# A change to a kernel

A Trainium2 kernel in raw Bass. Each change is traced through the code before it is run; then its result is given, and at the end why.

## The inputs

From the reference program:

~~~python
kernel_name = 'mk_recurrent_d2_jaxref_r4_91b905'
~~~

The reference program's inputs, by name, type and shape:

~~~text
L0_attn_x: float32 [4, 2048, 256]
L0_attn_w_qkv: float32 [768, 256]
L0_attn_w_out: float32 [256, 256]
L0_attn_b_out: float32 [256]
L0_ffn_gate_w: float32 [16, 256]
L0_ffn_We1: float32 [16, 127, 256]
L0_ffn_be1: float32 [16, 127]
L0_ffn_We3: float32 [16, 127, 256]
L0_ffn_be3: float32 [16, 127]
L0_ffn_We2: float32 [16, 255, 128]
L0_ffn_be2: float32 [16, 255]
L0_ffn_Ws1: float32 [255, 256]
L0_ffn_bs1: float32 [255]
L0_ffn_Ws3: float32 [255, 256]
L0_ffn_bs3: float32 [255]
L0_ffn_Ws2: float32 [255, 256]
L0_ffn_bs2: float32 [255]
L1_attn_W_q: float32 [256, 256]
L1_attn_W_k: float32 [256, 256]
L1_attn_W_v: float32 [256, 256]
L1_attn_W_o: float32 [256, 256]
L1_attn_gn_weight: float32 [256]
L1_attn_gn_bias: float32 [256]
L1_ffn_w_gate: float32 [704, 256]
L1_ffn_w_up: float32 [704, 256]
L1_ffn_w_down: float32 [256, 704]
~~~

## The kernel

This version passes the check below. Parts that the changes do not touch are left out, as marked.

~~~python
# ... lines 1 to 4 stand in the diff
ALU = mybir.AluOpType
ACT = mybir.ActivationFunctionType
AX = mybir.AxisListType.X
F32, F16, BF16, I32 = mybir.dt.float32, mybir.dt.float16, mybir.dt.bfloat16, mybir.dt.int32
P = 128
D = 256
C = D // P
BATCH, SEQ = 4, 2048
TOK = BATCH * SEQ
TILES = TOK // P
TB = SEQ // P
G = 4
GROUPS = TILES // G
H, DH = 16, 16
E, TOPK = 16, 2
INTER = 127
SINTER = 255
# ... lines 22 to 26 left out
FF = 704
FFC = -(-FF // P)
BLK = 16
SUB = 64
SUBS = P // SUB
RC = SUBS * C * SUB
CW = C * 2 * DH
Y_SCALE, ST_SCALE = 2.0 ** -4, 2.0 ** -8
WS = 64.0
EPS_LN, EPS_T, EPS_DEN, EPS_GN = 1e-5, 1e-6, 1e-6, 1e-5
LAG = 2
EXPERT_TILES = 2
# ... lines 39 to 42 left out
PACK = {}
# ... lines 44 to 48 left out
PACKQ = {"q": (0, D), "out": (D, D)}
# ... lines 50 to 52 left out
BIAS = {"e": (0, E * EB), "s13": (E * EB, 2 * SINTER), "s2": (E * EB + 2 * SINTER, OUTW),
# ... lines 54 to 57 left out
PACK1 = {}
_at = 0
for _name, _n in (("kv", 2 * D), ("q", D), ("out", D)):
    PACK1[_name] = (_at, _n)
    _at += _n
PACK1W = _at
GUW = C * 2 * 2 * FF
LATE = GUW + (2 * FF // P + FFC) * D
class Tile:
    def __init__(self, n, slot, pair, slot4=None):
        self.n, self.slot, self.pair, self.slot4 = n, slot, pair, slot4
def done4(t):
    return t.n + 5
def done(t):
    return t.n + (LAG + 1)
def prev(t):
    return t.n + LAG
def free(t):
    return t.n + 1
def landed(t):
    return 16 * t.pair + 16
def slot_free(t):
    return 16 * t.pair
def pipeline(eng, count, stages, slots=LAG, head=None):
# ... lines 82 to 84 left out
        for skew, stage in stages:
# ... lines 86 to 97 left out
        step(None, s)
def unrolled(count, stages, slots=LAG):
    depth = max(skew for skew, _ in stages)
    for s in range(count + depth):
# ... lines 102 to 107 stand in the diff
        self.nc, self.name, self.used = nc, name, []
        self.callback(self.clear)
    def clear(self):
        if self.used:
            self.nc.clear_and_free_semaphores(self.used)
            self.nc.all_engine_barrier()
    def sb(self, name, shape, dt=F32):
        return self.enter_context(self.nc.sbuf_tensor(f"{self.name}_{name}", shape, dt))
    def sem(self, name):
        self.used.append(self.nc.alloc_semaphore(name=f"{self.name}_{name}"))
        return self.used[-1]
    def sems(self, names):
        return [self.sem(n) for n in names.split()]
    def slot_sems(self, name):
        return [self.sem(f"{name}{u}") for u in range(LAG)]
def prime(eng, *sems):
    for s in sems:
        eng.sem_inc(s, LAG)
def through(eng, passed):
    eng.sem_inc(passed, 1)
# ... lines 128 to 133 left out
class SplitWeights:
    def __init__(self, ph, loads, jobs, stages=None):
        self.loads, self.jobs = loads, jobs
        self.stages = stages or [ph.sb(f"stage{n}", list(src.shape)) for n, (src, _, _) in enumerate(jobs)]
        self.landed_at = [ph.sem(f"stage{n}") for n in range(len(jobs))]
        self.const, self.hi, self.lo = ph.sems("wconst whi wlo")
    def sp_load(self, sp):
        for stage, ready, (src, _, _) in zip(self.stages, self.landed_at, self.jobs):
            sp.dma_start(stage[:], src).then_inc(ready, 16)
        for dst, src in self.loads:
            sp.dma_start(dst, src).then_inc(self.const, 16)
    def wait_constants(self, eng):
        eng.wait_ge(self.const, 16 * len(self.loads))
    def act_split(self, act):
        for stage, ready, (_, hi, _) in zip(self.stages, self.landed_at, self.jobs):
            act.wait_ge(ready, 16)
            act.activation(hi, stage[:], ACT.Copy, scale=WS).then_inc(self.hi, 1)
    def dve_split(self, dve):
        for n, (stage, (_, hi, lo)) in enumerate(zip(self.stages, self.jobs)):
            dve.wait_ge(self.hi, n + 1)
            dve.scalar_tensor_tensor(lo, stage[:], WS, hi, ALU.mult, ALU.subtract).then_inc(self.lo, 1)
    def wait_split(self, eng):
        eng.wait_ge(self.lo, len(self.jobs))
def as_float32(xT):
    return xT[:].rearrange("p t c m -> p t (c m)").bitcast(F32)
def token_groups(ap):
# ... lines 160 to 269 stand in the diff
    def __init__(self, ph, name, width, scale, work=None, rstep=None):
        self.width, self.blocks, self.scale_out = width, width // BLK, scale
        sb = lambda n, w, dt=F32: ph.sb(f"{name}_{n}", [P, LAG, w], dt)
        self.amax, self.step = sb("amax", self.blocks + 1), sb("step", self.blocks + 1)
        self.val = sb("val", width)
        self.big = sb("big", width, BF16)
        if rstep is None:
            own = sb("rstep", self.blocks)
            rstep = [own[:, u] for u in range(LAG)]
        self.rstep = rstep
        self.own_work = work is not None
        self.work = [self.val[:, u] if work is None else work[u % len(work)] for u in range(LAG)]
        self.work_free = prev if self.own_work and len(work) == 1 else free
        (self.am, self.st, self.rs, self.v, self.mg, self.up, self.q, self.xq, self.hi, self.lo, self.filled) = (
            ph.sem(f"{name}_{n}") for n in "amax step rstep v magic up q xq hi lo filled".split())
    def b3(self, a):
        return a.rearrange("p (b r) -> p b r", r=BLK)
    def wide(self, a):
        return a.unsqueeze(2).to_broadcast([P, self.blocks, BLK])
    def prime_act(self, act):
        prime(act, self.hi, self.mg)
    def prime_dve(self, dve):
        prime(dve, self.am, self.st, self.rs, self.v, self.up, self.q, self.xq)
        dve.memset(self.amax[:], 0.0).then_inc(self.filled, 1)
        dve.wait_ge(self.filled, 1)
    def prime_low(self, eng):
        prime(eng, self.lo)
    def dve_amax(self, dve, t, src):
        dve.tensor_reduce(self.amax[:, t.slot, 0:self.blocks], self.b3(src), AX, ALU.max,
                          apply_absolute_value=True).then_inc(self.am, 1)
    def dve_step(self, dve, t):
        u = t.slot
        dve.wait_ge(self.am, done(t))
        dve.tensor_scalar(self.step[:, u], self.amax[:, u], 1 / 6, 1e-12, ALU.mult, ALU.max).then_inc(self.st, 1)
    def dve_reciprocal(self, dve, t):
        u = t.slot
        dve.wait_ge(self.st, done(t))
        dve.reciprocal(self.rstep[u], self.step[:, u, 0:self.blocks]).then_inc(self.rs, 1)
# ... lines 308 to 316 left out
    def act_magic(self, act, t):
        u = t.slot
        act.wait_ge(self.v, done(t))
        act.wait_ge(self.q, free(t))
        act.activation(self.big[:, u], self.work[u], ACT.Abs, scale=self.MAGIC).then_inc(self.mg, 1)
    def dve_round(self, dve, t):
        u = t.slot
        dve.wait_ge(self.mg, done(t))
        dve.scalar_tensor_tensor(self.work[u], self.big[:, u], self.LEAST, self.work[u],
                                 ALU.max, ALU.subtract).then_inc(self.up, 1)
    def dve_grid(self, dve, t):
        u = t.slot
        dve.wait_ge(self.up, done(t))
        dve.scalar_tensor_tensor(self.work[u], self.big[:, u], self.LEAST, self.work[u],
                                 ALU.max, ALU.subtract).then_inc(self.q, 1)
    def dve_value(self, dve, t):
# ... lines 333 to 336 left out
        dve.tensor_tensor(self.b3(self.val[:, u]), self.b3(self.work[u]), self.wide(self.step[:, u, 0:self.blocks]),
                          ALU.mult).then_inc(self.xq, 1)
    def act_hi(self, act, t, out):
        act.wait_ge(self.xq, done(t))
        act.activation(out, self.shaped(t, out), ACT.Copy, scale=self.scale_out).then_inc(self.hi, 1)
    def low(self, eng, t, hi, lo):
        eng.wait_ge(self.hi, done(t))
        if self.scale_out == 1:
            eng.tensor_tensor(lo, self.shaped(t, hi), hi, ALU.subtract).then_inc(self.lo, 1)
        else:
            eng.scalar_tensor_tensor(lo, self.shaped(t, hi), self.scale_out, hi, ALU.mult, ALU.subtract).then_inc(self.lo, 1)
    def shaped(self, t, like):
        v = self.val[:, t.slot]
# ... lines 350 to 355 stand in the diff
    STEPS = GU_STEPS + DN_TILES
    WIN = 2
    def __init__(self, ph, ps, w_dram, ident, GU, DN):
        self.w_dram, self.ident = w_dram, ident
        self.win = ph.sb("win", [P, self.WIN, FF])
# ... lines 361 to 363 left out
        self.fq = Quant(ph, "fq", FF, WS)
        self.s_win = [ph.sem(f"win{n}") for n in range(self.STEPS)]
        self.s_turn, self.s_evac = ph.sems("wturn wevac")
        self.bank = ps[:, 7, :].bitcast(F16)
        self.groups = []
        for part in range(2):
# ... lines 370 to 374 left out
        both = 2 * FF // P
        for at, src, cs in ((0, self.dn_hi, range(0, 4)), (4, self.dn_hi, range(4, 8)), (8, self.dn_hi, range(8, both)),
                            (both, self.dn_lo, range(0, 3)), (both + 3, self.dn_lo, range(3, FFC))):
# ... lines 378 to 385 left out
    def sp_load(self, sp, n):
        if n >= self.WIN:
            sp.wait_ge(self.fq.v, LAG + n - self.WIN + 1)
        sp.dma_start(self.win[:, n % self.WIN], self.w_dram[:, n * FF:(n + 1) * FF]).then_inc(self.s_win[n], 16)
# ... lines 390 to 401 left out
    def dve_round(self, dve, n):
        t = self.tile(n)
        self.fq.dve_round(dve, t)
        self.fq.dve_grid(dve, t)
        self.fq.dve_value(dve, t)
    def dve_low(self, dve, n):
        self.fq.low(dve, self.tile(n), self.part16(n, 0), self.part16(n, 1))
    def act_magic(self, act, n):
        self.fq.act_magic(act, self.tile(n))
    def act_hi(self, act, n):
# ... lines 412 to 417 left out
    def pe_turn(self, pe, n):
        pe.wait_ge(self.fq.lo, LAG + (self.GU_STEPS if n < self.gu_groups else self.STEPS))
        if n:
            pe.wait_ge(self.s_evac, n)
        for k, tile in enumerate(self.groups[n][1]):
            ins = pe.transpose(self.bank[:, k * P:(k + 1) * P], tile, self.ident[:])
        ins.then_inc(self.s_turn, 1)
    def act_evacuate(self, act, n):
        dst, tiles = self.groups[n]
        act.wait_ge(self.s_turn, n + 1)
        src = self.bank[:, 0:len(tiles) * P]
# ... lines 429 to 472 stand in the diff
                            ins = split3(pe, bank, (x[:, c], x[:, C + c]), (GU[:, c, 0, cols], GU[:, c, 1, cols]),
                                         c == 0, c == C - 1)
# ... lines 475 to 543 stand in the diff
    EARLY = 3 * TILES // 4
    with Phase(nc, "front") as ph:
        weights = SplitWeights(ph, loads, jobs)
        xin = ph.sb("xin", [P, 4, G, D])
        stats = ph.sb("stats", [P, LAG, G, 6])
        mv = ph.sb("mv", [P, LAG, G, 2])
        ve, away, rstd, shift = (ph.sb(n, [P, LAG, G]) for n in ("ve", "away", "rstd", "shift"))
        xn = ph.sb("xn", [P, LAG, G, D])
        x16 = ph.sb("x16", [P, 4, G, 2 * D], F16)
# ... lines 553 to 559 left out
        m1, m2, a, b, w1, w2 = (ph.sb(n, [P, TILES]) for n in ("m1", "m2", "a", "b", "w1", "w2"))
# ... lines 561 to 567 left out
        s_xin, s_store = ([ph.sem(f"{n}{u}") for u in range(4)] for n in ("xin", "store"))
# ... lines 569 to 577 left out
        block = ph.enter_context(nc.Block())
        x_groups = token_groups(x_dram)
        half = lambda t, h: xT_all[:, t.n * G + 2 * h:t.n * G + 2 * h + 2].rearrange("p k c m -> p (k c m)")
# ... lines 581 to 584 left out
            def load(t):
                if t.n >= 4:
                    sp.wait_ge(s_xn, t.n - 3)
                sp.dma_start(xin[:, t.n % 4], x_groups[t.n]).then_inc(s_xin[t.n % 4], 16)
# ... lines 589 to 626 left out
            def part_lo(t):
                pool.wait_ge(s_hi, t.n + 1)
                pool.tensor_tensor(x16[:, t.n % 4, :, D:2 * D], xn[:, t.slot], x16[:, t.n % 4, :, 0:D],
                                   ALU.subtract).then_inc(s_lo, 1)
# ... lines 631 to 672 left out
            def weights_hi(t):
                if t.n == 1:
                    weights.act_split(act)
# ... lines 676 to 721 left out
            def statistics(t):
                dve.wait_ge(s_xin[t.n % 4], 16 * (t.n // 4) + 16)
                for k in range(G):
                    ins = dve.bn_stats(stats[:, t.slot, k], xin[:, t.n % 4, k])
                ins.then_inc(s_stats, 1)
# ... lines 727 to 839 left out
        th = ph.sb("th", [P, LAG, SINTER])
        u1 = ph.sb("u1", [P, LAG, SINTER])
        rows = late[:, LAG * 2 * D * 2 + 4 * 2 * D:LAG * 2 * D * 2 + 4 * 2 * D + 4 * 2 * D * 2].bitcast(F32).rearrange(
            "p (u k d) -> p u k d", u=4, k=2)
# ... lines 844 to 846 left out
        hT = ph.sb("hT", [P, 4, 2 * C, P], F16)
        x16 = late[:, LAG * 2 * D * 2:LAG * 2 * D * 2 + 4 * 2 * D].rearrange("p (u k) -> p u k", u=4)
# ... lines 849 to 855 left out
        s_hT, s_x16, s_scat = ([ph.sem(f"{n}{u}") for u in range(4)] for n in ("hT", "x16", "scat"))
# ... lines 857 to 866 left out
        block = ph.enter_context(nc.Block())
# ... lines 868 to 873 left out
            def turn(t):
                sp.wait_ge(s_hlo, done(t))
                if t.n >= 4:
                    sp.wait_ge(s_z, t.n - 4 + LAG + 1)
                sp.dma_start_transpose(hT[:, t.n % 4], hs16[:, t.n % 4].rearrange("p k d -> p (k d)")
                                       ).then_inc(s_hT[t.n % 4], 16)
# ... lines 880 to 1050 left out
    up, width, U = 2 * INTER, INTER + 1, EXPERT_TILES
# ... lines 1052 to 1055 left out
        th, u1 = ph.sb("th", [P, LAG, U, INTER]), ph.sb("u1", [P, LAG, U, INTER])
        rows = late[:, 0:4 * 2 * U * D * 2].bitcast(F32).rearrange("p (u j k d) -> p u j k d", u=4, j=2, k=U)
# ... lines 1058 to 1060 left out
        hT = ph.sb("hT", [P, 4, 2, U, P], F16)
# ... lines 1062 to 1068 left out
        s_store, s_hT = ([ph.sem(f"{n}{u}") for u in range(4)] for n in ("store", "hT"))
        hp = [ps[:, 2 + u, 0:U * up].rearrange("p (k n) -> p k n", k=U) for u in range(LAG)]
        op = [ps[:, 5 + u, 0:U * OUTW].rearrange("p (k n) -> p k n", k=U) for u in range(LAG)]
        block = ph.enter_context(nc.Block())
# ... lines 1073 to 1223 left out
def phase_attend_combine(nc, ps, xT_all, wq, B_out, ones2, ident, kvm16, x_dram, w_fp4, GU, DN, z_dram, rows_dram,
                         w_lo, w_hi, pos_lo, pos_hi, x1_dram):
    U, ROWS, SECOND, OUTS = 2, 6, 2, 3
# ... lines 1227 to 1229 left out
        q16 = ph.sb("q16", [P, LAG, 2, C, N], F16)
# ... lines 1231 to 1240 left out
        ops = [ps[:, 4 + u, :].rearrange("p (k d) -> p k d", k=U) for u in range(OUTS)]
        y, ob = ph.sb("y", [P, ROWS, G, D]), ph.sb("ob", [P, SECOND, G, D])
        xin, zin = ph.sb("xin", [P, LAG, G, D]), ph.sb("zin", [P, LAG, G, D])
# ... lines 1244 to 1254 left out
        weights = WeightRounding(ph, ps, w_fp4, ident, GU, DN)
# ... lines 1256 to 1263 left out
        block = ph.enter_context(nc.Block())
# ... lines 1265 to 1287 left out
            def turn(t):
                sp.wait_ge(s_ohi, done(t))
                sp.wait_ge(s_olo, done(t))
                sp.wait_ge(s_out, free(t))
                sp.dma_start_transpose(oT[:, t.slot].rearrange("p k c m -> p (k c) m"),
                                       o16[:, t.slot].rearrange("p k a d -> p (k a d)")).then_inc(s_oT[t.slot], 16)
# ... lines 1294 to 1580 left out
def phase_retention(nc, ps, xT_all, w1, tables, ident, ystat, yT_all, late):
    parity, causal, kdecay, qdecay, sdecay, keep_state = tables
    DIAG, U = 2 * D + DH, 3
    with Phase(nc, "ret") as ph:
# ... lines 1585 to 1592 left out
        q16 = ph.sb("q16", [P, U, 2, C, P], F16)
# ... lines 1594 to 1606 left out
        turned = ps[:, 7, D:2 * D].bitcast(F16)
        block = ph.enter_context(nc.Block())
# ... lines 1609 to 1833 left out
        def _(pool):
# ... lines 1835 to 1849 left out
            def states_lo(t):
                u = t.slot4
                pool.wait_ge(s_sthi, after(t))
                pool.tensor_tensor(st16[:, u, 1], state[:, u], st16[:, u, 0], ALU.subtract).then_inc(s_stlo, 1)
            pipeline(pool, TILES, [(4, states_lo), (2, keys_lo), (3, queries_lo), (4, scores_lo)], 3)
def phase_output(nc, ps, ystat, gn, blocks32, mhalf, yT_all, w1, x1_dram, g1_all, out_dram, late):
    BC, ROWS, TURNED = BATCH * C, 6, 3
    with Phase(nc, "out") as ph:
        agg = ph.sb("agg", [P, BC, 2])
        m, d, e, ve, rstd = (ph.sb(n, [P, BC]) for n in "m d e ve rstd".split())
# ... lines 1860 to 1866 stand in the diff
        ops = [ps[:, 2 * u:2 * u + 2, :].rearrange("p b (k d) -> p (b k) d", d=D) for u in range(TURNED)]
        block = ph.enter_context(nc.Block())
        @block.sync
        def _(sp):
            def load(t):
                if t.n >= ROWS:
                    sp.wait_ge(s_store[t.n % ROWS], 16 * (t.n // ROWS))
                sp.dma_start(x1[:, t.n % ROWS], token_groups(x1_dram)[t.n]).then_inc(s_in[t.n % ROWS], 16)
            def store(t):
                sp.wait_ge(s_sum, t.n + 1)
                sp.dma_start(token_groups(out_dram)[t.n], x1[:, t.n % ROWS]).then_inc(s_store[t.n % ROWS], 16)
# ... lines 1878 to 1881 left out
        def _(pe):
# ... lines 1883 to 1886 left out
            def project(t):
# ... lines 1888 to 1899 left out
        def _(dve):
# ... lines 1901 to 1916 left out
            dve.tensor_scalar(ve[:], ps[:, 7, 0:BC], EPS_GN, None, ALU.add).then_inc(s_ve, 1)
            dve.wait_ge(s_rstd, 1)
            a, off = affine[:, 0], affine[:, 1]
            wide = lambda k: gn[:, k].unsqueeze(1).to_broadcast([P, BATCH, C])
            flat = lambda v: v.rearrange("p (b c) -> p b c", c=C)
            step(dve.tensor_tensor(flat(a), flat(rstd[:]), wide(0), ALU.mult))
            step(dve.tensor_tensor(d[:], ps[:, 6, 0:BC], a, ALU.mult))
            dve.tensor_tensor(flat(off), wide(1), flat(d[:]), ALU.subtract).then_inc(s_affine, 1)
# ... lines 1925 to 1935 stand in the diff
            act.wait_ge(s_affine, 1)
            def normalise(t):
                u, b = t.n % TURNED, t.n // (TB // G)
                if t.n >= TURNED:
                    act.wait_ge(s_lo, t.n - TURNED + 1)
                    act.wait_ge(s_o, t.n - TURNED + 1)
                for c in range(C):
                    ins = act.activation(yn[:, u, c], yT_all[:, t.n * G:(t.n + 1) * G, c], ACT.Identity,
                                         scale=affine[:, 0, b * C + c:b * C + c + 1], bias=affine[:, 1, b * C + c:b * C + c + 1])
# ... lines 1945 to 1949 left out
        def _(pool):
            pool.wait_ge(s_ve, 1)
            pool.tensor_tensor(rstd[:], ve[:], mhalf[:, 0:BC], ALU.pow).then_inc(s_rstd, 1)
            def part_lo(t):
# ... lines 1954 to 1959 left out
def program(nc, a):
    scratch = lambda n, shape, dt=F32: nc.dram_tensor(n, shape, dt, kind="Internal").ap()
    x16_dram = scratch("x16_dram", [TOK, 2 * D], F16)
    slots_dram = scratch("slots_dram", [SLOT_TILES * P, 2 * D], F16)
    z_dram, x1_dram = (scratch(n, [TOK, D]) for n in ("z_dram", "x1_dram"))
    rows_dram = scratch("rows_dram", [SLOT_TILES * P, D])
    b_dram = scratch("b_dram", [2, 1, BIASW], F16)
    with Phase(nc, "all") as keep:
        ps = keep.enter_context(nc.psum_tensor("ps", [P, 8, 512], F32))
        ident = keep.sb("ident", [P, P], F16)
        ones2 = keep.sb("ones2", [P, P], F16)
        mhalf = keep.sb("mhalf", [P, 2 * G])
        xT_all = keep.sb("xT_all", [P, TILES, 2 * C, P], F16)
        blocks2 = keep.sb("blocks2", [P, C * P])
        blocks = blocks2[:, 0:P]
        mhalf8 = keep.sb("mhalf8", [P, BATCH * C])
        late = keep.sb("late", [P, LATE], F16)
        GU = late[:, 0:GUW].rearrange("p (c k n) -> p c k n", c=C, k=2)
        DN = late[:, GUW:LATE].rearrange("p (c d) -> p c d", d=D)
        with Phase(nc, "moe0") as keep0:
# ... lines 1980 to 1984 left out
            with Phase(nc, "l0") as l0:
# ... lines 1986 to 1991 left out
                with Phase(nc, "l0moe") as l0moe:
# ... lines 1993 to 2020 left out
                    with Phase(nc, "moe") as moe:
# ... lines 2022 to 2024 left out
                        phase_experts(nc, ps, E16, B16, ones2, mhalf[:, G:2 * G].rearrange("p (k u) -> p k u", k=2),
                                      tile_expert, slots_dram, rows_dram, late, kv_sum, kvm16, blocks, heads)
                phase_attend_combine(nc, ps, xT_all, wq, B_out, ones2, ident, kvm16, a["x"], a["w_fp4"], GU, DN, z_dram,
                                     rows_dram, w_lo, w_hi, pos_lo, pos_hi, x1_dram)
        layer1(nc, a, ps, ident, mhalf, mhalf8, blocks2, xT_all, x1_dram, GU, DN, late)
# ... lines 2030 to 2057 stand in the diff
    chunks = lambda w: w.reshape(-1, P, w.shape[1])
    wqkv = np.asarray(i["L0_attn_w_qkv"])
    out = {"x": np.asarray(i["L0_attn_x"]).reshape(TOK, D)}
    out["w_pack0"] = chunks(np.concatenate([
        T("L0_ffn_gate_w"), wqkv[D:3 * D].T, T("L0_ffn_Ws1"), T("L0_ffn_Ws3"), T("L0_ffn_Ws2")], axis=1))
# ... lines 2063 to 2079 left out
    out["c_parity"] = np.tile(p // DH % 2 == np.arange(2), (1, 1)).astype(f)
    causal = (dist[None, :] >= dist[:, None]) * (ST_SCALE * np.ones((SUB, SUB)))
    out["c_causal"] = np.tile(causal, (2, RC // SUB)).astype(f)
    out["c_kdecay"] = np.tile((np.repeat(gamma, DH)[None] ** -dist[:, None].astype(float)) / WS, (2, 1)).astype(f)
    per_row = np.repeat(gamma, DH).reshape(C, P).T
    qd = per_row[:, :, None] ** dist * (Y_SCALE / ST_SCALE / np.sqrt(DH) / WS)
    out["c_qdecay"] = np.tile(qd, (1, 1, SUBS)).astype(f)
# ... lines 2087 to 2089 left out
    out["c_keep"] = np.tile(1.0 - ending, (P, 1)).astype(f)
# ... lines 2091 to 2116 left out
~~~

## The check

Each version is built for the chip and then run in the instruction-level simulator with its race detector on. The run must end, and the outputs must be finite and agree with the reference within bounds. A version can fail by a data race, a semaphore race, a deadlock, NaN or inf, wrong values, a read of memory that it has not written, or a refusal by the build. The simulator fills memory that was never written with NaN and refuses most reads of bytes that still belong to an earlier tile.

## Change 1, to the kernel above

~~~diff
--- before.py
+++ after.py
@@ -1,4 +1,5 @@
 from contextlib import ExitStack
+import math
 import numpy as np
 import concourse.bass as bass
 from concourse import mybir
@@ -102,6 +103,13 @@
         for skew, stage in stages:
             if 0 <= s - skew < count:
                 stage(Tile(s - skew, (s - skew) % LAG, (s - skew) // LAG, (s - skew) % slots))
+def pair_of(t):
+    return Tile(t.n // 2, t.slot4 // 2, t.n // 4)
+def even(stage):
+    def run(t):
+        if t.slot4 % 2 == 0:
+            stage(pair_of(t))
+    return run
 class Phase(ExitStack):
     def __init__(self, nc, name):
         super().__init__()
@@ -160,110 +168,6 @@
     return ap.rearrange("(g k p) d -> g p k d", k=G, p=P)
 def token_tiles(ap):
     return ap.rearrange("(t p) d -> t p d", p=P)
-def phase_norm_fp4(nc, ps, x_dram, mhalf, xT_all, xq_T):
-    with Phase(nc, "normB") as ph:
-        xin = ph.sb("xin", [P, 4, G, D])
-        stats = ph.sb("stats", [P, LAG, G, 6])
-        mv = ph.sb("mv", [P, LAG, G, 2])
-        ve, away, rstd, shift = (ph.sb(n, [P, LAG, G]) for n in ("ve", "away", "rstd", "shift"))
-        xn = ph.sb("xn", [P, LAG, G, D])
-        x16 = ph.sb("x16", [P, LAG, G, 2 * D], F16)
-        q16 = ph.sb("q16", [P, LAG, G, 2 * D], F16)
-        fq = Quant(ph, "fq", G * D, 1.0,
-                   work=[ps[:, 2 * u:2 * u + 2, :].rearrange("p b k -> p (b k)") for u in range(LAG)],
-                   rstep=[ps[:, 4, u * 64:(u + 1) * 64] for u in range(LAG)])
-        s_turn, s_qturn = (ph.slot_sems(n) for n in ("turn", "qturn"))
-        s_xin = [ph.sem(f"xin{n}") for n in range(4)]
-        s_stats, s_mv, s_ve, s_rstd, s_shift, s_xn, s_hi, s_lo, s_pass = ph.sems(
-            "stats mv ve rstd shift xn hi lo pass")
-        block = ph.enter_context(nc.Block())
-        x_groups = token_groups(x_dram)
-        rows = lambda t: xn[:, t.slot].rearrange("p k d -> p (k d)")
-        @block.sync
-        def _(sp):
-            def load(t):
-                if t.n >= 4:
-                    sp.wait_ge(s_xn, t.n - 4 + LAG + 1)
-                sp.dma_start(xin[:, t.n % 4], x_groups[t.n]).then_inc(s_xin[t.n % 4], 16)
-            def turned(dst, src, t):
-                return (dst[:, t.n * G:(t.n + 1) * G].rearrange("p k c m -> p (k c) m"),
-                        src[:, t.slot].rearrange("p k d -> p (k d)"))
-            def turn(t):
-                sp.wait_ge(s_lo, done(t))
-                sp.dma_start_transpose(*turned(xT_all, x16, t)).then_inc(s_turn[t.slot], 16)
-            def turn_q(t):
-                sp.wait_ge(fq.lo, done(t))
-                sp.dma_start_transpose(*turned(xq_T, q16, t)).then_inc(s_qturn[t.slot], 16)
-            unrolled(GROUPS, [(0, load), (3, turn), (5, turn_q)])
-            for u in range(LAG):
-                sp.wait_ge(s_turn[u], 16 * (GROUPS // LAG))
-                sp.wait_ge(s_qturn[u], 16 * (GROUPS // LAG))
-        @block.gpsimd
-        def _(pool):
-            prime(pool, s_rstd, s_shift, s_lo)
-            fq.prime_low(pool)
-            def rsqrt(t):
-                pool.wait_ge(s_ve, done(t))
-                pool.wait_ge(s_xn, free(t))
-                pool.tensor_tensor(rstd[:, t.slot], ve[:, t.slot], mhalf[:, 0:G], ALU.pow).then_inc(s_rstd, 1)
-                pool.wait_ge(s_rstd, done(t))
-                pool.tensor_tensor(shift[:, t.slot], away[:, t.slot], rstd[:, t.slot], ALU.mult).then_inc(s_shift, 1)
-            def part_lo(t):
-                pool.wait_ge(s_hi, done(t))
-                pool.tensor_tensor(x16[:, t.slot, :, D:2 * D], xn[:, t.slot], x16[:, t.slot, :, 0:D],
-                                   ALU.subtract).then_inc(s_lo, 1)
-            pipeline(pool, GROUPS, [(0, rsqrt), (3, lambda t: fq.low(pool, t, q16[:, t.slot, :, 0:D], q16[:, t.slot, :, D:2 * D])),
-                                    (1, part_lo)])
-        @block.vector
-        def _(dve):
-            prime(dve, s_stats, s_mv, s_ve)
-            fq.prime_dve(dve)
-            def statistics(t):
-                dve.wait_ge(s_xin[t.slot4], 16 * (t.n // 4) + 16)
-                for k in range(G):
-                    ins = dve.bn_stats(stats[:, t.slot, k], xin[:, t.slot4, k])
-                ins.then_inc(s_stats, 1)
-            def variance(t):
-                dve.wait_ge(s_stats, done(t))
-                through(dve, s_pass)
-                for k in range(G):
-                    ins = dve.bn_aggr(mv[:, t.slot, k], stats[:, t.slot, k])
-                ins.then_inc(s_mv, 1)
-                dve.wait_ge(s_mv, done(t))
-                dve.wait_ge(s_shift, free(t))
-                dve.tensor_scalar(away[:, t.slot], mv[:, t.slot, :, 0], -1.0, None, ALU.mult)
-                dve.tensor_scalar(ve[:, t.slot], mv[:, t.slot, :, 1], EPS_LN, None, ALU.add).then_inc(s_ve, 1)
-            def maxima(t):
-                dve.wait_ge(s_xn, done(t))
-                fq.dve_amax(dve, t, rows(t))
-            pipeline(dve, GROUPS, [(0, statistics),
-                                   (1, maxima),
-                                   (0, variance),
-                                   (2, lambda t: fq.dve_round(dve, t)),
-                                   (1, lambda t: fq.dve_step(dve, t)),
-                                   (2, lambda t: fq.dve_grid(dve, t)),
-                                   (1, lambda t: fq.dve_reciprocal(dve, t)),
-                                   (2, lambda t: fq.dve_value(dve, t)),
-                                   (1, lambda t: fq.dve_scale(dve, t, rows(t)))], 4)
-        @block.scalar
-        def _(act):
-            prime(act, s_xn, s_hi)
-            fq.prime_act(act)
-            def normalise(t):
-                act.wait_ge(s_shift, done(t))
-                act.wait_ge(s_lo, free(t))
-                act.wait_ge(fq.v, free(t))
-                for k in range(G):
-                    ins = act.activation(xn[:, t.slot, k], xin[:, t.slot4, k], ACT.Identity,
-                                         scale=rstd[:, t.slot, k:k + 1], bias=shift[:, t.slot, k:k + 1])
-                ins.then_inc(s_xn, 1)
-                act.wait_ge(s_xn, done(t))
-                act.wait_ge(s_turn[t.slot], slot_free(t))
-                act.activation(x16[:, t.slot, :, 0:D], xn[:, t.slot], ACT.Copy).then_inc(s_hi, 1)
-            def quantised_hi(t):
-                act.wait_ge(s_qturn[t.slot], slot_free(t))
-                fq.act_hi(act, t, q16[:, t.slot, :, 0:D])
-            pipeline(act, GROUPS, [(0, normalise), (2, quantised_hi), (1, lambda t: fq.act_magic(act, t))], 4)
 class Quant:
     MAGIC = 2.0 ** 22
     LEAST = 1.5 * 2.0 ** 22
@@ -350,6 +254,35 @@
         if len(like.shape) == 3:
             v = v.rearrange("p (k d) -> p k d", d=like.shape[2])
         return v
+class QuantApart(Quant):
+    def dve_step(self, dve, t):
+        u = t.slot
+        dve.wait_ge(self.am, done(t))
+        dve.wait_ge(self.xq, free(t))
+        dve.tensor_scalar(self.step[:, u], self.amax[:, u], 1 / 6, 1e-12, ALU.mult, ALU.max).then_inc(self.st, 1)
+    def dve_scale(self, dve, t, src):
+        u = t.slot
+        dve.wait_ge(self.rs, done(t))
+        dve.wait_ge(self.q, self.work_free(t))
+        dve.scalar_tensor_tensor(self.b3(self.work[u]), self.b3(src), 1 - 2.0 ** -22,
+                                 self.wide(self.rstep[u]), ALU.mult, ALU.mult).then_inc(self.v, 1)
+    def act_magic(self, act, t):
+        u = t.slot
+        act.wait_ge(self.v, done(t))
+        act.wait_ge(self.xq, free(t))
+        act.activation(self.big[:, u], self.work[u], ACT.Abs, scale=self.MAGIC).then_inc(self.mg, 1)
+    def dve_grid(self, dve, t):
+        u = t.slot
+        dve.wait_ge(self.up, done(t))
+        dve.scalar_tensor_tensor(self.big[:, u], self.big[:, u], self.LEAST, self.work[u],
+                                 ALU.max, ALU.subtract).then_inc(self.q, 1)
+    def pool_value(self, pool, t):
+        u = t.slot
+        pool.wait_ge(self.q, done(t))
+        pool.wait_ge(self.hi, free(t))
+        pool.wait_ge(self.lo, free(t))
+        pool.tensor_tensor(self.b3(self.val[:, u]), self.b3(self.big[:, u]), self.wide(self.step[:, u, 0:self.blocks]),
+                           ALU.mult).then_inc(self.xq, 1)
 class WeightRounding:
     GU_TILES, DN_TILES = 2 * FF // P, D // P
     GU_STEPS = GU_TILES * D // FF
@@ -429,44 +362,83 @@
         if n >= self.gu_groups:
             src = src.rearrange("p (c m) -> p c m", m=D)
         act.activation(dst, src, ACT.Copy).then_inc(self.s_evac, 1)
-def phase_ffn(nc, ps, xq_T, GU, DN, loads, jobs):
-    half, both = FF // 2, 2 * FF // P
+def phase_norm_ffn(nc, ps, x_dram, mhalf, xT_all, xq_T, GU, DN, W1, apart, loads, jobs):
+    half, both, K, U = FF // 2, 2 * FF // P, 11, 2
+    PAIRS = TILES // U
     with Phase(nc, "ffn") as ph:
+        rows = W1[:].rearrange("p c k n -> p (c k n)").bitcast(F32).rearrange("p (a u k d) -> p a u k d", a=2, u=LAG, k=U)
+        xin, xn = rows[:, 0], rows[:, 1]
+        rows16 = apart[:].rearrange("p (a u k d) -> p a u k d", a=2, u=LAG, k=U)
+        x16, q16 = rows16[:, 0], rows16[:, 1]
+        flat = lambda v: v.rearrange("p k d -> p (k d)")
+        stats = ph.sb("stats", [P, LAG, U, 6])
+        mv = ph.sb("mv", [P, LAG, U, 2])
+        ve, away, rstd, shift = (ph.sb(n, [P, LAG, U]) for n in ("ve", "away", "rstd", "shift"))
         th = ph.sb("th", [P, LAG, 2, half])
+        up0 = ph.sb("up0", [P, LAG, half])
         h = ph.sb("h", [P, LAG, FF])
-        h16 = ph.sb("h16", [P, 4, 2 * FF], F16)
-        hT = ph.sb("hT", [P, 4, both, P], F16)
+        h16 = ph.sb("h16", [P, LAG, 2 * FF], F16)
+        hT = ph.sb("hT", [P, LAG, both, P], F16)
         gate = [ps[:, 2 * k, 0:half] for k in range(2)]
         upp = [ps[:, 2 * k + 1, 0:half] for k in range(2)]
         spare = ps[:, 4:6, :].rearrange("p b k -> p (b k)")
-        fq = Quant(ph, "fq", FF, 1.0, work=[spare[:, 0:FF]],
-                   rstep=[spare[:, FF + u * 64:FF + u * 64 + FF // BLK] for u in range(LAG)])
-        later = hT[:, 1:4].rearrange("p u c m -> p (u c m)").bitcast(F32)
-        weights = SplitWeights(ph, loads, jobs, [later[:, n * PACK1W:(n + 1) * PACK1W] for n in range(len(jobs))])
+        down_ps = ps[:, 6, 0:D]
+        at = [FF + u * 64 for u in range(2 * LAG)]
+        fq = QuantApart(ph, "fq", FF, 1.0, work=[spare[:, 0:FF]],
+                        rstep=[spare[:, at[u]:at[u] + FF // BLK] for u in range(LAG)])
+        nq = Quant(ph, "nq", U * D, 1.0, work=[ps[:, 7, :]],
+                   rstep=[spare[:, at[LAG + u]:at[LAG + u] + U * D // BLK] for u in range(LAG)])
+        stage = nq.val[:].rearrange("p u k -> p (u k)")
+        s_xin, s_turn, s_qturn, s_hT = (ph.slot_sems(n) for n in ("xin", "turn", "qturn", "hT"))
+        s_stats, s_mv, s_ve, s_rstd, s_shift, s_xn, s_hi, s_lo, s_pass = ph.sems(
+            "stats mv ve rstd shift xn hi lo pass")
         s_up, s_th, s_h = ([ph.sem(f"{n}{k}") for k in range(2)] for n in ("up", "th", "h"))
-        s_down, s_g, s_pass = ph.sems("down g pass")
-        s_hT = [ph.sem(f"hT{n}") for n in range(4)]
-        down_ps = [ps[:, 6 + u, 0:D] for u in range(LAG)]
+        s_upc, s_down, s_g, s_const, s_whi, s_wlo = ph.sems("upc down g const whi wlo")
+        s_stage = [ph.sem(f"stage{n}") for n in range(len(jobs))]
         block = ph.enter_context(nc.Block())
+        x_pairs = x_dram.rearrange("(n k p) d -> n p k d", k=U, p=P)
         @block.sync
         def _(sp):
-            def turn(t):
+            def load(p):
+                if p.n >= LAG:
+                    sp.wait_ge(s_xn, p.n - LAG + LAG + 1)
+                sp.dma_start(xin[:, p.slot], x_pairs[p.n]).then_inc(s_xin[p.slot], 16)
+            def turn_x(p):
+                sp.wait_ge(s_lo, done(p))
+                sp.dma_start_transpose(xT_all[:, U * p.n:U * p.n + U].rearrange("p k c m -> p (k c) m"),
+                                       flat(x16[:, p.slot])).then_inc(s_turn[p.slot], 16)
+            def turn_q(p):
+                sp.wait_ge(nq.lo, done(p))
+                sp.dma_start_transpose(xq_T[:, U * p.n:U * p.n + U].rearrange("p k c m -> p (k c) m"),
+                                       flat(q16[:, p.slot])).then_inc(s_qturn[p.slot], 16)
+                if p.n == PAIRS - 1:
+                    for u in range(LAG):
+                        sp.wait_ge(s_turn[u], 16 * (PAIRS // LAG))
+                        sp.wait_ge(s_qturn[u], 16 * (PAIRS // LAG))
+                    for dst, src in loads:
+                        sp.dma_start(dst, src).then_inc(s_const, 16)
+                    sp.dma_start(stage, jobs[0][0]).then_inc(s_stage[0], 16)
+            def turn_h(t):
                 sp.wait_ge(fq.lo, done(t))
-                through(sp, s_pass)
-                sp.wait_ge(s_down, t.n + 1)
-                through(sp, s_pass)
-                sp.dma_start_transpose(hT[:, t.slot4], h16[:, t.slot4]).then_inc(s_hT[t.slot4], 16)
-            weights.sp_load(sp)
-            pipeline(sp, TILES, [(0, turn)], 4)
-            weights.wait_constants(sp)
+                sp.wait_ge(s_down, free(t))
+                sp.dma_start_transpose(hT[:, t.slot], h16[:, t.slot]).then_inc(s_hT[t.slot], 16)
+            unrolled(TILES, [(0, even(load)), (6, even(turn_x)), (9, even(turn_q)), (K + 6, turn_h)], 4)
+            sp.wait_ge(s_wlo, 1)
+            sp.dma_start(stage, jobs[1][0]).then_inc(s_stage[1], 16)
+            sp.wait_ge(s_const, 16 * len(loads))
         @block.tensor
         def _(pe):
-            prime(pe, *s_up)
-            pe.sem_inc(s_down, 4)
+            prime(pe, *s_up, s_down)
             def project(k):
                 def stage(t):
                     x = xq_T[:, bass.ds(t.n, 1)].rearrange("p o c m -> p (o c) m")
-                    pe.wait_ge(s_h[k], prev(t))
+                    if k == 0:
+                        if t.slot4 % 2 == 0:
+                            pe.wait_ge(s_qturn[t.slot4 // 2], landed(pair_of(t)))
+                        pe.wait_ge(s_th[0], prev(t))
+                        pe.wait_ge(s_upc, prev(t))
+                    else:
+                        pe.wait_ge(s_h[1], prev(t))
                     for n, bank in ((0, gate[k]), (1, upp[k])):
                         cols = slice(n * FF + k * half, n * FF + (k + 1) * half)
                         for c in range(C):
@@ -475,69 +447,141 @@
                     ins.then_inc(s_up[k], 1)
                 return stage
             def down(t):
-                pe.wait_ge(s_hT[t.slot4], 16 * (t.n // 4) + 16)
-                pe.wait_ge(s_g, free(t))
+                pe.wait_ge(s_hT[t.slot], landed(t))
+                pe.wait_ge(s_g, prev(t))
                 for c in range(both + FFC):
-                    ins = pe.matmul(down_ps[t.slot], hT[:, t.slot4, c % both], DN[:, c], start=c == 0,
+                    ins = pe.matmul(down_ps, hT[:, t.slot, c % both], DN[:, c], start=c == 0,
                                     stop=c == both + FFC - 1, skip_group_check=True)
                 ins.then_inc(s_down, 1)
-            pipeline(pe, TILES, [(5, down), (0, project(0)), (0, project(1))], 4)
+            pipeline(pe, TILES, [(7, down), (0, project(0)), (0, project(1))], 4)
         @block.scalar
         def _(act):
+            prime(act, s_xn, s_hi, *s_th, s_upc, s_g)
             fq.prime_act(act)
-            prime(act, *s_th, s_g)
-            weights.act_split(act)
+            nq.prime_act(act)
+            def normalise(p):
+                act.wait_ge(s_shift, done(p))
+                act.wait_ge(s_lo, free(p))
+                act.wait_ge(nq.v, free(p))
+                for k in range(U):
+                    ins = act.activation(xn[:, p.slot, k], xin[:, p.slot, k], ACT.Identity,
+                                         scale=rstd[:, p.slot, k:k + 1], bias=shift[:, p.slot, k:k + 1])
+                ins.then_inc(s_xn, 1)
+            def upper(p):
+                act.wait_ge(s_xn, done(p))
+                act.wait_ge(s_turn[p.slot], slot_free(p))
+                act.activation(x16[:, p.slot, :, 0:D], xn[:, p.slot], ACT.Copy).then_inc(s_hi, 1)
+            def quantised_hi(p):
+                act.wait_ge(s_qturn[p.slot], slot_free(p))
+                nq.act_hi(act, p, q16[:, p.slot, :, 0:D])
             def sigmoid(k):
                 def stage(t):
                     act.wait_ge(s_up[k], done(t))
                     act.wait_ge(s_h[k], free(t))
                     act.activation(th[:, t.slot, k], gate[k], ACT.Silu, scale=1 / WS).then_inc(s_th[k], 1)
                 return stage
+            def up_copy(t):
+                act.wait_ge(s_up[0], done(t))
+                act.activation(up0[:, t.slot], upp[0], ACT.Copy, scale=1 / WS).then_inc(s_upc, 1)
             def hidden_hi(t):
-                act.wait_ge(s_hT[t.slot4], 16 * (t.n // 4))
-                fq.act_hi(act, t, h16[:, t.slot4, 0:FF])
+                act.wait_ge(s_hT[t.slot], slot_free(t))
+                fq.act_hi(act, t, h16[:, t.slot, 0:FF])
             def output(t):
-                act.wait_ge(s_down, done4(t))
+                act.wait_ge(s_down, done(t))
                 out = as_float32(xq_T)[:, bass.ds(t.n, 1)].rearrange("p o d -> p (o d)")
-                act.activation(out, down_ps[t.slot], ACT.Silu, scale=1 / WS).then_inc(s_g, 1)
-            pipeline(act, TILES, [(0, sigmoid(0)),
-                                  (6, output),
-                                  (0, sigmoid(1)),
-                                  (2, hidden_hi),
-                                  (1, lambda t: fq.act_magic(act, t))], 4)
+                act.activation(out, down_ps, ACT.Silu, scale=1 / WS).then_inc(s_g, 1)
+            def weights_hi(t):
+                for n, job in enumerate(jobs):
+                    if isinstance(t.n, int) and t.n == TILES - 6 + 5 * n:
+                        act.wait_ge(s_stage[n], 16)
+                        act.activation(job[1], stage, ACT.Copy, scale=WS).then_inc(s_whi, 1)
+            pipeline(act, TILES, [(K, sigmoid(0)), (K, up_copy), (6, even(lambda p: nq.act_magic(act, p))),
+                                  (K + 5, hidden_hi), (K, sigmoid(1)), (K + 8, output), (3, even(normalise)),
+                                  (4, even(upper)), (7, even(quantised_hi)), (K + 8, weights_hi),
+                                  (K + 2, lambda t: fq.act_magic(act, t))], 4)
         @block.vector
         def _(dve):
+            prime(dve, s_stats, s_mv, s_ve, s_h[1])
             fq.prime_dve(dve)
-            prime(dve, *s_h)
-            def swish(k):
-                def stage(t):
-                    u = t.slot
-                    dve.wait_ge(s_th[k], done(t))
-                    dve.wait_ge(fq.v, free(t))
-                    dve.scalar_tensor_tensor(h[:, u, k * half:(k + 1) * half], th[:, u, k], 1 / WS, upp[k],
-                                             ALU.mult, ALU.mult).then_inc(s_h[k], 1)
-                return stage
+            nq.prime_dve(dve)
+            def statistics(t):
+                u, k = t.slot4 // 2, t.slot4 % 2
+                dve.wait_ge(s_xin[u], landed(Tile(t.n // 2, u, t.n // 4)))
+                dve.bn_stats(stats[:, u, k], xin[:, u, k]).then_inc(s_stats, 1)
+            def variance(p):
+                dve.wait_ge(s_stats, U * p.n + U + LAG)
+                through(dve, s_pass)
+                for k in range(U):
+                    ins = dve.bn_aggr(mv[:, p.slot, k], stats[:, p.slot, k])
+                ins.then_inc(s_mv, 1)
+                dve.wait_ge(s_mv, done(p))
+                dve.wait_ge(s_shift, free(p))
+                dve.tensor_scalar(away[:, p.slot], mv[:, p.slot, :, 0], -1.0, None, ALU.mult)
+                dve.tensor_scalar(ve[:, p.slot], mv[:, p.slot, :, 1], EPS_LN, None, ALU.add).then_inc(s_ve, 1)
+            def maxima_norm(p):
+                dve.wait_ge(s_xn, done(p))
+                nq.dve_amax(dve, p, flat(xn[:, p.slot]))
+            def swish(t):
+                u = t.slot
+                dve.wait_ge(s_th[1], done(t))
+                dve.wait_ge(fq.v, free(t))
+                dve.scalar_tensor_tensor(h[:, u, half:FF], th[:, u, 1], 1 / WS, upp[1],
+                                         ALU.mult, ALU.mult).then_inc(s_h[1], 1)
             def maxima(t):
                 for ready in s_h:
                     dve.wait_ge(ready, done(t))
                 fq.dve_amax(dve, t, h[:, t.slot])
             def weights_lo(t):
-                if isinstance(t.n, int) and t.n == 0:
-                    weights.dve_split(dve)
-            pipeline(dve, TILES, [(1, swish(0)),
-                                  (1, swish(1)),
-                                  (2, weights_lo),
-                                  (1, maxima),
-                                  (2, lambda t: fq.dve_round(dve, t)),
-                                  (1, lambda t: fq.dve_step(dve, t)),
-                                  (2, lambda t: fq.dve_grid(dve, t)),
-                                  (1, lambda t: fq.dve_reciprocal(dve, t)),
-                                  (2, lambda t: fq.dve_value(dve, t)),
-                                  (1, lambda t: fq.dve_scale(dve, t, h[:, t.slot]))])
+                for n, job in enumerate(jobs):
+                    if isinstance(t.n, int) and t.n == TILES - 6 + 5 * n:
+                        dve.wait_ge(s_whi, n + 1)
+                        dve.scalar_tensor_tensor(job[2], stage, WS, job[1], ALU.mult, ALU.subtract).then_inc(s_wlo, 1)
+            pipeline(dve, TILES, [(0, statistics),
+                                  (K + 1, swish),
+                                  (K + 2, maxima),
+                                  (1, even(variance)),
+                                  (K + 3, lambda t: fq.dve_round(dve, t)),
+                                  (K + 2, lambda t: fq.dve_step(dve, t)),
+                                  (5, even(maxima_norm)),
+                                  (6, even(lambda p: nq.dve_round(dve, p))),
+                                  (K + 3, lambda t: fq.dve_grid(dve, t)),
+                                  (K + 2, lambda t: fq.dve_reciprocal(dve, t)),
+                                  (5, even(lambda p: nq.dve_step(dve, p))),
+                                  (6, even(lambda p: nq.dve_grid(dve, p))),
+                                  (5, even(lambda p: nq.dve_reciprocal(dve, p))),
+                                  (5, even(lambda p: nq.dve_scale(dve, p, flat(xn[:, p.slot])))),
+                                  (K + 2, lambda t: fq.dve_scale(dve, t, h[:, t.slot])),
+                                  (6, even(lambda p: nq.dve_value(dve, p))),
+                                  (K + 8, weights_lo)], 4)
         @block.gpsimd
         def _(pool):
+            prime(pool, s_rstd, s_shift, s_lo, s_h[0])
             fq.prime_low(pool)
-            pipeline(pool, TILES, [(0, lambda t: fq.low(pool, t, h16[:, t.slot4, 0:FF], h16[:, t.slot4, FF:2 * FF]))], 4)
+            nq.prime_low(pool)
+            def rsqrt(p):
+                pool.wait_ge(s_ve, done(p))
+                pool.wait_ge(s_xn, free(p))
+                pool.tensor_tensor(rstd[:, p.slot], ve[:, p.slot], mhalf[:, 0:U], ALU.pow).then_inc(s_rstd, 1)
+                pool.wait_ge(s_rstd, done(p))
+                pool.tensor_tensor(shift[:, p.slot], away[:, p.slot], rstd[:, p.slot], ALU.mult).then_inc(s_shift, 1)
+            def part_lo(p):
+                pool.wait_ge(s_hi, done(p))
+                pool.tensor_tensor(x16[:, p.slot, :, D:2 * D], xn[:, p.slot], x16[:, p.slot, :, 0:D],
+                                   ALU.subtract).then_inc(s_lo, 1)
+            def quantised_lo(p):
+                nq.low(pool, p, q16[:, p.slot, :, 0:D], q16[:, p.slot, :, D:2 * D])
+            def swish(t):
+                u = t.slot
+                pool.wait_ge(s_upc, done(t))
+                pool.wait_ge(s_th[0], done(t))
+                pool.wait_ge(fq.v, free(t))
+                pool.tensor_tensor(h[:, u, 0:half], th[:, u, 0], up0[:, u], ALU.mult).then_inc(s_h[0], 1)
+            pipeline(pool, TILES, [(K + 1, swish),
+                                   (2, even(rsqrt)),
+                                   (K + 4, lambda t: fq.pool_value(pool, t)),
+                                   (5, even(part_lo)),
+                                   (8, even(quantised_lo)),
+                                   (K + 5, lambda t: fq.low(pool, t, h16[:, t.slot, 0:FF], h16[:, t.slot, FF:2 * FF]))], 4)
 def phase_front(nc, ps, x_dram, ident, mhalf, mhalf8, xT_all, x16_dram, gate, scores, loads, jobs, consts, w_lo, w_hi,
                 pos_lo, pos_hi, tile_expert, slots_dram, zeros, spare, b16, b_dram, B16, B_out, s_zeroed):
     fewer, rev, tile_start, padding, ones, spread = consts
@@ -1860,7 +1904,7 @@
         affine = ph.sb("affine", [P, 2, BC])
         y16 = ph.sb("y16", [P, TURNED, 2, C, G, P], F16)
         yn = late[:, 0:TURNED * C * G * P * 2].bitcast(F32).rearrange("p (u c k m) -> p u c k m", u=TURNED, c=C, k=G)
-        x1, prod = ph.sb("x1", [P, ROWS, G, D]), ph.sb("prod", [P, LAG, G, D])
+        x1, prod = ph.sb("x1", [P, ROWS, G, D]), ph.sb("prod", [P, G, D])
         s_step, s_mean, s_e, s_var, s_ve, s_rstd, s_affine = ph.sems("step mean e var ve rstd affine")
         s_yn, s_hi, s_lo, s_o, s_prod, s_sum = ph.sems("yn hi lo o prod sum")
         s_in, s_store = ([ph.sem(f"{n}{u}") for u in range(ROWS)] for n in ("in", "store"))
@@ -1925,11 +1969,13 @@
             def add(t):
                 u = t.n % ROWS
                 dve.wait_ge(s_o, t.n + 1)
-                dve.scalar_tensor_tensor(prod[:, t.slot], ops[t.n % TURNED], 1 / WS, g1_all[:, t.n * G:(t.n + 1) * G], ALU.mult,
+                if t.n:
+                    dve.wait_ge(s_sum, t.n)
+                dve.scalar_tensor_tensor(prod[:], ops[t.n % TURNED], 1 / WS, g1_all[:, t.n * G:(t.n + 1) * G], ALU.mult,
                                          ALU.mult).then_inc(s_prod, 1)
                 dve.wait_ge(s_prod, t.n + 1)
                 dve.wait_ge(s_in[u], 16 * (t.n // ROWS) + 16)
-                dve.tensor_tensor(x1[:, u], prod[:, t.slot], x1[:, u], ALU.add).then_inc(s_sum, 1)
+                dve.tensor_tensor(x1[:, u], prod[:], x1[:, u], ALU.add).then_inc(s_sum, 1)
             unrolled(GROUPS, [(0, add)])
         @block.scalar
         def _(act):
@@ -2030,28 +2076,30 @@
 def layer1(nc, a, ps, ident, mhalf, mhalf8, blocks2, xT_all, x1_dram, GU, DN, late):
     with Phase(nc, "l1") as l1:
         xq_T = l1.sb("xq_T", [P, TILES, 2 * C, P], F16)
-        phase_norm_fp4(nc, ps, x1_dram, mhalf, xT_all, xq_T)
-        with Phase(nc, "l1b") as l1:
-            yT_all = as_float32(xT_all).rearrange("p t (c m) -> p t c m", c=C)
-            W1 = l1.sb("W1", [P, C, 2, PACK1W], F16)
-            ystat = l1.sb("ystat", [P, C, TILES, 6])
-            gn = l1.sb("gn", [P, 2, C])
-            def w1(name, c, part, lo=0, n=None):
-                at, width = PACK1[name]
-                return W1[:, c, part, at + lo:at + lo + (width if n is None else n)]
-            with Phase(nc, "tables") as tb:
-                parity = tb.sb("parity", [P, 2])
-                causal = tb.sb("causal", [P, RC])
-                kdecay, qdecay = tb.sb("kdecay", [P, D]), tb.sb("qdecay", [P, C, P])
-                sdecay = tb.sb("sdecay", [P, CW])
-                keep_state = tb.sb("keep_state", [P, TILES])
-                tables = ((parity, "c_parity"), (causal, "c_causal"), (kdecay, "c_kdecay"), (qdecay, "c_qdecay"),
-                          (sdecay, "c_sdecay"), (keep_state, "c_keep"), (gn, "gn"))
-                phase_ffn(nc, ps, xq_T, GU, DN, [(dst[:], a[name]) for dst, name in tables],
-                          [(a["w_pack1"][c], W1[:, c, 0], W1[:, c, 1]) for c in range(C)])
-                phase_retention(nc, ps, xT_all, w1, (parity, causal, kdecay, qdecay, sdecay, keep_state), ident,
-                                ystat, yT_all, late)
-            phase_output(nc, ps, ystat, gn, blocks2[:, 0:P], mhalf8, yT_all, w1, x1_dram, as_float32(xq_T), a["out"], late)
+        yT_all = as_float32(xT_all).rearrange("p t (c m) -> p t c m", c=C)
+        W1 = l1.sb("W1", [P, C, 2, PACK1W], F16)
+        apart = l1.sb("apart", [P, 8 * 2 * D], F16)
+        at = [0]
+        def place(shape):
+            n, lo = math.prod(shape), at[0]
+            at[0] += n
+            v = apart[:, 2 * lo:2 * lo + 2 * n].bitcast(F32)
+            names = "abc"[:len(shape)]
+            return v if len(shape) == 1 else v.rearrange(f"p ({' '.join(names)}) -> p {' '.join(names)}",
+                                                         **dict(zip(names[1:], shape[1:])))
+        ystat, gn = place([C, TILES, 6]), place([2, C])
+        parity, causal, kdecay, qdecay = place([2]), place([RC]), place([D]), place([C, P])
+        sdecay, keep_state = place([CW]), place([TILES])
+        def w1(name, c, part, lo=0, n=None):
+            at, width = PACK1[name]
+            return W1[:, c, part, at + lo:at + lo + (width if n is None else n)]
+        tables = ((parity, "c_parity"), (causal, "c_causal"), (kdecay, "c_kdecay"), (qdecay, "c_qdecay"),
+                  (sdecay, "c_sdecay"), (keep_state, "c_keep"), (gn, "gn"))
+        phase_norm_ffn(nc, ps, x1_dram, mhalf, xT_all, xq_T, GU, DN, W1, apart, [(dst, a[name]) for dst, name in tables],
+                       [(a["w_pack1"][c], W1[:, c, 0], W1[:, c, 1]) for c in range(C)])
+        phase_retention(nc, ps, xT_all, w1, (parity, causal, kdecay, qdecay, sdecay, keep_state), ident,
+                        ystat, yT_all, late)
+        phase_output(nc, ps, ystat, gn, blocks2[:, 0:P], mhalf8, yT_all, w1, x1_dram, as_float32(xq_T), a["out"], late)
 def host_layout(i):
     c = np.ascontiguousarray
     T = lambda n: np.asarray(i[n]).T
~~~

### Trace

1. The hunks, in order.
   - Imports `math`.
   - Adds `pair_of` and `even`.
   - Removes `phase_norm_fp4`.
   - Adds `QuantApart`: grid written into `big`, value computed on Pool.
   - Replaces `phase_ffn` by `phase_norm_ffn`. `xin`/`xn` lie in `W1` and `x16`/`q16` in `apart`. PSUM banks 0-3 hold gate/up, 4-5 `spare`, 6 a single `down_ps`, 7 `nq.work`. The semaphores `s_g`, `s_down`, `s_hT`, `s_up`, `s_th`, `s_h`, `s_upc` and `s_stage` are touched, and the skews are based on K = 11.
   - In `phase_output`, `prod` becomes one buffer.
   - `layer1` places the tables, `ystat` and `gn` in `apart`.

2. Pair indexing. With four slots, tiles 0, 2, 4 give pairs n = 0, 1, 2, slots 0, 1, 0 and `pair` 0, 0, 1. Tile 62 gives pair 31, slot 1, pair 15. `landed` is then 16, 16, 32 and finally 256, which matches 16 DMAs per slot. Statistics wait `U * p.n + U + LAG`: for pair 0 that is 4, prime 2 plus two increments. The indexing is consistent.

3. Do the overlays fit?
   - `W1` has 2*2*1024 = 4096 fp16, or 2048 fp32; `xin` and `xn` need 2*2*2*256 = 2048.
   - `apart` has 4096 fp16; `x16` and `q16` need 2*2*2*512 = 4096.
   - The placed tables take 768 + 4 + 2 + 256 + 256 + 256 + 64 + 64 = 1670 fp32 of 2048.
   - `stage` is 2*512 = 1024 fp32, equal to PACK1W.
   - In `spare` the last rstep starts at 704 + 192 = 896 and ends at 928 of 1024.

   All of them fit.

4. Can table loads hit live `x16`/`q16`? At pair 31 SP waits `s_turn[u]` and `s_qturn[u]` for 16 * 16 = 256, then issues the loads and the stage DMA. The q turn came after `nq.lo`, the last reader of `nq.val`. ACT writes `W1` only after `s_stage[0]`, so the readers of `xin`/`xn` are behind it by that chain. The second stage load waits `s_wlo` 1, after both ACT and DVE have read the first stage. These reuses are ordered.

5. Banks 4 and 5: can ACT read `fq.work` (columns 0:704, reaching into bank 5) while DVE writes rstep in bank 5? The Trainium skill's PSUM page makes two engines in one bank and quadrant an error. DVE issues `fq.dve_scale` late in a step. What follows before the next `fq.dve_round` is `nq.dve_value` (bank 7), statistics, swish (bank 3), maxima and variance. `dve_round` waits `self.mg`, so ACT's read has finished before either `dve_reciprocal` or `nq.dve_scale` touches bank 5. Closed by `dve.wait_ge(self.mg, done(t))`.

6. Operands: Pool's `pool_value`, `swish` and `rsqrt` use SBUF only. Each DVE quantiser operation takes at most one PSUM tensor input (`work`, or `rstep` beside SBUF `src`). `up0` has no wait of its own in `up_copy`, but ACT runs `sigmoid(0)(t)` before it, and that waits `s_h[0]` at `free(t)`, which means Pool has read tile t-2. No fault arises there.

7. PE against ACT: the down bank is now single. The PE list is `[(7, down), (0, project(0)), (0, project(1))]`, run in list order by `for skew, stage in stages`. `down(t)` has `pe.wait_ge(s_g, prev(t))`, which is n + 2. `s_g` is primed to 2 by ACT and each `output` adds 1, so `down(n)` needs outputs 0..n-1.
   - PE step 7: down(0) needs `s_g` 2. Primed, so it passes once hT 0 lands; then project tile 7.
   - PE step 8: down(1) needs `s_g` 3, that is output(0). Only afterwards is project tile 8 issued.

8. When does ACT reach output(0)? Its skew is K + 8 = 19, so ACT step 19. The stages of that step come in the order `(K, sigmoid(0))`, `(K, up_copy)`, nq magic (tile 13 is odd, skipped), `(K + 5, hidden_hi)`, `(K, sigmoid(1))`, `(K + 8, output)`. `sigmoid(0)` there has tile 19 - 11 = 8 and executes `act.wait_ge(s_up[0], done(t))`, value 8 + 3 = 11. PE primed `s_up[0]` to 2 and tiles 0..7 bring it to 10. The eleventh count is project(0) of tile 8.

9. Does that close a cycle? Project(0) tile 8 stands behind down(1)'s wait on the PE queue. Down(1) waits for output(0). Output(0) stands behind sigmoid(0) tile 8 on the ACT queue. That one waits for project(0) tile 8. No other instruction increments `s_g` or `s_up[0]` in the printed lines: their primes are `prime(act, s_xn, s_hi, *s_th, s_upc, s_g)` and `prime(pe, *s_up, s_down)`. A wait blocks its own in-order instruction stream, so the cycle is not a matter of timing.

10. Could the old spacing show a miscount? Before, down had skew 5 and waited `free(t)`, n + 1. Down(s-5) therefore needed output(s-7), with skew 6 at ACT step s-1, before sigmoid(0) of tile s. That leaves one step of room. Now down(s-7) needs output(s-8), which sits K-relative at step s, behind `sigmoid(0)` of tile s. The room is gone and the order inside the step decides against it. The pipeline's left-out lines concern loop form; the printed step loop fixes the stage order, and step 8 of PE may be prologue or body with the same order.

11. Is everything up to there able to run? hT 0 needs fq.lo(0), from Pool at step K + 5, ACT hidden_hi(0) at step 16 and SP at s = 17. ACT step 16 needs project tile 5, which PE issues before down(0). ACT steps 17 and 18 need tiles 6 and 7; project 7 follows down(0), whose hT comes from work of ACT step 16. So the run reaches PE step 8 and stops there.

12. Remaining places. `prod` as one buffer is guarded by `dve.wait_ge(s_sum, t.n)` before the overwrite. The weight stages at tiles 58 and 63 fall on steps 77 and 82, in the drained tail. SP sends the second stage after the last `turn_h`, with no dependence back on ACT step 82. The total SBUF space cannot be formed from the printed lines.

13. Weighing: overlays, bank sharing and pair counts hold. The certain fault is the ring down(1), output(0), sigmoid(0) of tile 8, project(0) of tile 8, met on every schedule early in the merged phase. The forecast is a deadlock.

Verdict before the run: it deadlocks (chance of passing: 4 in 100).

### Result

The version deadlocked.

~~~text
DeadlockException: Deadlock detected!
simulate(): machine quiescent with 41 timeline(s) still parked — deadlock:
  core 0 I-19218: parked on SemWait { wait: SyncWait { sync_type: semaphore, id: 135, ant_name: Some("ffn_xn"), wait_mode: sem_ge_imm, wait_value: Some(11), wait_reg: None }, receive_overhead_ns: 0 }
  core 0 I-19807: parked on SemWait { wait: SyncWait { sync_type: semaphore, id: 147, ant_name: Some("ffn_g"), wait_mode: sem_ge_imm, wait_value: Some(3), wait_reg: None }, receive_overhead_ns: 29 }
~~~

## Trying a fix

Steps 7 to 9 found it: `ffn_g` parked at 3 is `down(1)` waiting for output(0). `ffn_xn` at 11 fits the stalled normalisation behind ACT step 19. The repair must issue project(0) of tile 8 before `down(1)`; one more step of PE skew does so.

~~~diff
--- before.py
+++ after.py
@@ -454,5 +454,5 @@
                                     stop=c == both + FFC - 1, skip_group_check=True)
                 ins.then_inc(s_down, 1)
-            pipeline(pe, TILES, [(7, down), (0, project(0)), (0, project(1))], 4)
+            pipeline(pe, TILES, [(8, down), (0, project(0)), (0, project(1))], 4)
         @block.scalar
         def _(act):
~~~

At PE step s, down(s-8) needs output(s-9), in ACT step s+10, where `sigmoid(0)` reads tile s-1, already projected. Output(s-8) still finds its down done. `turn_h(n)` needs down(n-2), which then depends only on output(n-3) and project(n+5), both available by ACT step n+16. No buffer gains a second live tile. The remaining risk is a race or numerical fault later in the merged phase that the deadlock hid, or the left-out loop form. Chance of passing: 80 in 100.

The patched version passed the check.

The run confirms that the merged phase now ends with outputs within bounds; the patched version was not run on a chip. The patch cures the fault. It puts `down` one PE step later and keeps the single bank and every other part of the change. Moving `output` ahead of `sigmoid(0)` in the ACT list would also open this ring (not run), so "must issue project(0) of tile 8 before `down(1)`" was too strong. The forecast's "depends only on output(n-3) and project(n+5)" leaves out `s_hT`, which `down(n-2)` also awaits.

## Why change 1 failed

The deciding rule is that a wait blocks its own in-order stream, so a cyclic wait across two streams never clears; the code gives the order of each stream. The old kernel had room against it: skew 5, `free(t)` and two down banks. The Trainium skill's page "Debugging Trainium Hangs" lists unsatisfiable semaphore waits as a cause of hangs, so a chip would hang too (not run).

The trace in hindsight. The forecast of a deadlock was right. Steps 7 to 9 decided it and hold on a recount. Step 10's comparison also holds: the old `down(s-5)` needed `output(s-7)` at ACT step s-1.

Step 10 touches the left-out loop lines of `pipeline`; the two runs fit the order that the printed step loop gives. The patched version keeps the overlays, bank sharing and single `prod` that steps 3 to 6 and 12 closed, so the simulator accepts them; a chip was not run.

To carry over. When a buffer loses a slot and its wait asks for a later tile (here `free(t)` became `prev(t)`), or when a skew changes, recompute the skew between producer and consumer: write out one step of both queues in list order and check that the awaited consumer does not stand behind work the waiting producer has still to issue.
